# A change to a kernel

A Trainium2 kernel in raw Bass. Each change is traced through the code before it is run; then its result is given, and at the end why.

## The inputs

From the reference program:

~~~python
kernel_name = 'mk_sandwich_d1_jaxref_r8_f3b1ac'
~~~

The reference program's inputs, by name, type and shape:

~~~text
L0_attn_hidden_states: float32 [2, 512, 512]
L0_attn_in_proj_w: float32 [10304, 512]
L0_attn_conv_weight: float32 [6144, 4]
L0_attn_conv_bias: float32 [6144]
L0_attn_dt_bias: float32 [64]
L0_attn_A_log: float32 [64]
L0_attn_D: float32 [64]
L0_attn_norm_weight: float32 [4096]
L0_attn_out_proj_w: float32 [512, 4096]
L0_ffn_gate_q: int32 [1792, 512]
L0_ffn_gate_s: float32 [1792, 4]
L0_ffn_up_q: int32 [1792, 512]
L0_ffn_up_s: float32 [1792, 4]
L0_ffn_down_q: int32 [512, 1792]
L0_ffn_down_s: float32 [512, 14]
~~~

## The kernel

This version passes the check below. Parts that the changes do not touch are left out, as marked.

~~~python
from contextlib import ExitStack
import concourse.bass as bass
from concourse import mybir
F32 = mybir.dt.float32
F32R = mybir.dt.float32r
I32 = mybir.dt.int32
ALU = mybir.AluOpType
ACT = mybir.ActivationFunctionType
P = 128
DM = 512
NB, L = 2, 512
T = NB * L
NH, HD, NS = 64, 64, 128
NG = 8
HG = NH // NG
Q = 128
NC = L // Q
NT = T // Q
KT = DM // P
GW = HG * HD
CT = GW // P
NTILE = 2 + 2 * CT
NCONV = 2 + CT
TAPS = 4
NPAR = NCONV * (TAPS + 1) + 2 * CT
PD, PNW = NCONV * (TAPS + 1), NCONV * (TAPS + 1) + CT
FI = 1792
FT = FI // P
EPS = 1e-5
NU = NB * NG
DT, WE, CUM, DEC = range(4)
TILES = [(True, 0), (True, 1), (True, 2), (False, 0), (True, 3), (True, 4), (True, 5), (False, 1), (False, 2), (False, 3)]
BANKS = [0, 1, 2, 0, 1, 2, 0, 1, 2, 1]
ACC_SLOTS = [k % 2 if conv else None for conv, k in TILES]
ALL_CONV = 7
SLOTS = [([0], [1]), ([2, 3], [4]), ([5], [6, 7]), ([8], [9])]
SPLIT_AT = [1, 1, 2, 2, 3, 3, 4, 4, 5, 5]
ROUNDS = [[0, 1, 2], [3], [4], [5, 6]]
ROUND_AFTER = 6
def parts_of(rounds, after=False):
    for r in rounds:
        for p in (3, 2, 1, 0):
            if 0 <= r - p < NT and (r < ROUND_AFTER or (r > ROUND_AFTER or p == 3) == after):
                yield p, r - p
def tiles_up_to(n, conv):
    return sum(k == conv for k, _ in TILES[:n])
def last_user(n, same):
    back = [m for m in range(n) if same[m] == same[n]]
    return (back[-1], 0) if back else (max(m for m in range(NTILE) if same[m] == same[n]), 1)
def mixer_and_ffn(nc, x, win, wdt, wo, parg, hpar, consts, gu_q, gu_s, dn_q, dn_s, out):
    cum_dram = nc.dram_tensor("cum_dram", [NG, NT, HG * Q], F32, kind="Internal").ap()
    ecum_dram = nc.dram_tensor("ecum_dram", [NG, NT, 2, CT * Q], F32, kind="Internal").ap()
    with ExitStack() as ctx:
        def sem(name):
            return ctx.enter_context(nc.semaphore(name))
        def sb(name, shape, dt, scope=ctx):
            return scope.enter_context(nc.sbuf_tensor(name, shape, dt))
# ... lines 58 to 63 left out
        ln_ve = sb("ln_ve", [P, 32], F32)
        ln_rs = sb("ln_rs", [P, 32], F32)
        ln_sh = sb("ln_sh", [P, NT], F32)
        mhalf = sb("mhalf", [P, 1], F32)
        ident, tri, mask4, ones = (con[:, i, :] for i in range(4))
        mix = ExitStack()
        w_hi = sb("w_hi", [P, NTILE, KT, P], F32R, mix)
        w_lo = sb("w_lo", [P, NTILE, KT, P], F32R, mix)
        wo_hi = sb("wo_hi", [P, CT, DM], F32R, mix)
        wo_lo = sb("wo_lo", [P, CT, DM], F32R, mix)
        w_raw = sb("w_raw", [P, 2, KT * P], F32, mix)
        wo_raw = sb("wo_raw", [P, CT, DM], F32, mix)
        xc = sb("xc", [P, NB, NCONV, L], F32, mix)
        gate = sb("gate", [P, NB, CT, L], F32, mix)
        acc = sb("acc", [P, 2, L], F32, mix)
        th = sb("th", [P, L], F32, mix)
        cumb = sb("cumb", [P, 2, HG, Q], F32, mix)
        ecum = sb("ecum", [P, 2, CT, Q], F32, mix)
# ... lines 82 to 93 left out
        cur = sb("cur", [P, NB, 4, NC, HG], F32, mix)
        par = sb("par", [P, NG, NPAR], F32, mix)
        cpar = sb("cpar", [P, NB, NPAR], F32, mix)
        hp = sb("hp", [NH, 4], F32, mix)
        rms = sb("rms", [P, 2], F32, mix)
        mix.close()
        ffn = ExitStack()
        f_q = sb("f_q", [P, 2 * DM], I32, ffn)
        f_s = sb("f_s", [P, 2 * DM], F32, ffn)
        f_hi = sb("f_hi", [P, 2, 2 * DM], F32R, ffn)
        f_lo = sb("f_lo", [P, 2, 2 * DM], F32R, ffn)
        f_th = sb("f_th", [P, 2 * NB, L], F32, ffn)
        xin = sb("xin", [P, 4, DM], F32, ffn)
        h_hi = sb("h_hi", [P, FT, T], F32R, ffn)
        h_lo = sb("h_lo", [P, FT, T], F32R, ffn)
        ffn.close()
        bank = [ctx.enter_context(nc.psum_tensor(f"bank{i}", [P, DM], F32)) for i in range(8)]
        B_OP, B_XT, B_S, B_YD, B_YO = bank[3:8]
        s_x = [sem(f"s_x{t}") for t in range(NT)]
# ... lines 113 to 120 left out
        normed, xtp, xt_hi_done, xt_lo_done = (sem(n) for n in ("normed", "xtp", "xt_hi_done", "xt_lo_done"))
# ... lines 122 to 125 left out
        w_hi_done, w_lo_done, wo_hi_done, wo_lo_done = (
            sem(n) for n in ("w_hi_done", "w_lo_done", "wo_hi_done", "wo_lo_done"))
# ... lines 128 to 131 left out
        sm_done, bt_done, xdt_done, m_done, yl_done, t1_done, y_done, h_done, z_lo_done = (
            sem(n) for n in ("sm_done", "bt_done", "xdt_done", "m_done", "yl_done", "t1_done", "y_done",
                             "h_done", "z_lo_done"))
# ... lines 135 to 146 left out
        def wait(eng, s, n):
            if not isinstance(n, int) or n > 0:
                eng.wait_ge(s, n)
        def groups(eng, body):
            body(0)
            with eng.Fori(1, NG - 1) as g:
                body(g)
            body(NG - 1)
        def pairs(eng, body):
            body(0)
            with eng.Fori(1, FT // 2 - 1) as j:
                body(j)
            body(FT // 2 - 1)
        def following(b, c, u, more):
            return (b, c + 1, u) if c < NC - 1 else (1 - b, 0, u + 1) if more else None
        def half(i):
            return slice(i % 2 * DM, (i % 2 + 1) * DM)
        def x2_bank(t):
            return bank[t % 2 + t // NC * 6]
        def last_group(g):
            return isinstance(g, int) and g == NG - 1
        def steps(g):
            for b in range(NB):
                for c in range(NC):
                    more = not (b == NB - 1 and last_group(g))
                    yield b, c, g * NB + b, (g * NB + b) * NC + c, more, (g + b), 1 - b
        def wait_tile_read(eng, n, u):
            if TILES[n][0]:
                wait(eng, taps, u * NCONV + tiles_up_to(n + 1, True))
            else:
                wait(eng, xc_done, u * NTILE + n + 1)
        def cumb_loads(u, c):
            return u * (NC // 2) + c // 2 + 1
        def ecum_loads(u, c):
            return u + 1 if c == 2 else u * 2 + (c + 1) // 2
        def wait_y(eng, u, q, c):
            if c == 0:
                eng.wait_ge(yl_done, q + 1)
            else:
                eng.wait_ge(y_done, u * (NC - 1) + c)
# ... lines 187 to 196 left out
        def _(sp):
# ... lines 198 to 203 left out
            def load_w(g, n):
                wait(sp, w_hi_done, g * NTILE + n - 1)
                wait(sp, w_lo_done, g * NTILE + n - 1)
                sp.dma_start(w_raw[:, n % 2, :], win[g, :, n, :]).then_inc(s_raw[n % 2], 16)
            def load_wo(g):
                wait(sp, wo_lo_done, g * CT)
                sp.dma_start(wo_raw[:], wo[g]).then_inc(s_woraw, 16)
            def load_chunk(g, b, c, u, q):
                t = b * NC + c
                wait(sp, yd_done, q - 1)
                sp.dma_start(cumb[:, c % 2, :, :].rearrange("p h i -> p (h i)"),
                             cum_dram[g, t, :].unsqueeze(0).broadcast_to([P, HG * Q])).then_inc(s_cumb[c % 2], 16)
                if c > 0:
                    wait(sp, y_done, u * (NC - 1) + (0, 0, -1, 1)[c])
                    for par_ in range(2):
                        sp.dma_start(ecum[par_ * HD:(par_ + 1) * HD, c % 2, :, :].rearrange("p h i -> p (h i)"),
                                     ecum_dram[g, t, par_, :].unsqueeze(0).broadcast_to([HD, CT * Q])
                                     ).then_inc(s_ecum[c % 2], 16)
# ... lines 222 to 225 left out
            for g in range(NG):
                sp.dma_start(cum_dram[g].rearrange("t (h i) -> h t i", h=HG),
                             cum_h[g * HG:(g + 1) * HG, :].rearrange("h (t i) -> h t i", t=NT)).then_inc(s_scr, 16)
                for hh in range(2):
                    sp.dma_start(ecum_dram[g, :, hh, :].rearrange("t (h i) -> h t i", h=CT),
                                 ecum_h[g * HG + hh:(g + 1) * HG:2, :].rearrange("h (t i) -> h t i", t=NT)
                                 ).then_inc(s_scr, 16)
            sp.wait_ge(s_scr, 16 * 3 * NG)
            load_chunk(0, 0, 0, 0, 0)
            load_chunk(0, 0, 1, 0, 1)
            def body(g):
                for b, c, u, q, more, gn, bn in steps(g):
                    if c < NC - 2:
                        load_chunk(g, b, c + 2, u, q + 2)
                    elif more:
                        load_chunk(gn, bn, c + 2 - NC, u + 1, q + 2)
                    st = b * NC + c
                    if not last_group(g):
                        for n in range(NTILE):
                            if SPLIT_AT[n] == st + 1:
                                load_w(g + 1, n)
                        if st == 1:
                            load_wo(g + 1)
                    if not more and c == 0:
                        sp.wait_ge(ip_done, NU * NTILE)
                        for t in range(NB * 2):
                            load_x(t)
                        load_f(0)
            def load_x(t):
                wait(sp, x2tp, t - 3)
                sp.dma_start(xin[:, t % 4, :], x[t * P:(t + 1) * P, :]).then_inc(s_xin[t % 4], 16)
            def load_f(i):
                wait(sp, f_lo_done, i)
                sp.dma_start(f_q[:], gu_q[i]).then_inc(s_fq, 16)
                sp.dma_start(f_s[:], gu_s[i].unsqueeze(0).broadcast_to([P, 2 * DM])).then_inc(s_fs, 16)
            def load_down(i):
                wait(sp, f_lo_done, FT + max(i - 1, 0))
                w = half(i)
                sp.dma_start(f_q[:, w], dn_q[i]).then_inc(s_down[i % 2], 16)
                sp.dma_start(f_s[:, w], dn_s[i].unsqueeze(0).broadcast_to([P, DM])).then_inc(s_down[i % 2], 16)
# ... lines 266 to 277 left out
        def _(pe):
            pe.wait_ge(s_con, 16)
            for t in range(NT):
                pe.wait_ge(normed, t + 1)
                wait(pe, xt_lo_done, t - 1)
                for k in range(KT):
                    last = nc.tensor.transpose(bank[t % 2][:, k * P:(k + 1) * P], oacc[:, t, k * P:(k + 1) * P], ident)
                last.then_inc(xtp, 1)
            def split_product(o, l_hi, l_lo, r_hi, r_lo, first, final):
                nc.tensor.matmul(o, l_hi, r_hi, start=first, stop=False)
                nc.tensor.matmul(o, l_hi, r_lo, start=False, stop=False)
                return nc.tensor.matmul(o, l_lo, r_hi, start=False, stop=final)
            pe.wait_ge(wdt_split, 2)
            pe.wait_ge(xt_lo_done, NT)
            for b in range(NB):
                s = slice(b * L, (b + 1) * L)
# ... lines 294 to 297 left out
            def project(g, b, n, u):
                k0 = u * NTILE + n
                wait(pe, w_hi_done, g * NTILE + n + 1)
                wait(pe, w_lo_done, g * NTILE + n + 1)
                m, back = last_user(n, BANKS)
                wait_tile_read(pe, m, u - back)
                s = slice(b * L, (b + 1) * L)
                for k in range(KT):
                    last = split_product(bank[BANKS[n]][:], w_hi[:, n, k, :], w_lo[:, n, k, :],
                                         xT_hi[:, k, s], xT_lo[:, k, s], k == 0, k == KT - 1)
                last.then_inc(ip_done, 1)
# ... lines 309 to 316 left out
            pe.wait_ge(pre_dve, 8)
            nc.tensor.matmul(bank[6][:], tri, a_tok, start=True, stop=True).then_inc(pre_pe, 1)
            nc.tensor.matmul(bank[7][:], ones, a_tok, start=True, stop=True).then_inc(pre_pe, 1)
            project(0, 0, 3, 0)
            pe.wait_ge(pre_dve, 9)
# ... lines 322 to 327 left out
            def sum_squares(q):
                pe.wait_ge(ysum, q + 1)
                wait(pe, oacc_done, q)
                nc.tensor.matmul(B_OP[:, 0:1], ysq[:, 0:Q], ones[:, 0:1], start=True, stop=True).then_inc(ssq_done, 1)
            def out_project(g, q, changes):
                pe.wait_ge(z_hi_done, q + 1)
                pe.wait_ge(z_lo_done, q + 1)
                pe.wait_ge(wo_hi_done, (g + 1) * CT)
                pe.wait_ge(wo_lo_done, (g + 1) * CT)
                pe.wait_ge(h_done, changes)
                for k in range(CT):
                    last = split_product(B_OP[:], z_hi[:, k, :], z_lo[:, k, :], wo_hi[:, k, :], wo_lo[:, k, :],
                                         k == 0, k == CT - 1)
                last.then_inc(op_done, 1)
            def by_token(b, c, u, q):
                s = slice(c * Q, (c + 1) * Q)
                pe.wait_ge(xc_done, u * NTILE + ALL_CONV)
                wait(pe, sm_done, q)
                wait(pe, bt_done, q)
                nc.tensor.matmul(B_S[:, 0:Q], xc[:, b, 0, s], xc[:, b, 1, s], start=True, stop=True)
                nc.tensor.transpose(B_S[:, Q:2 * Q], xc[:, b, 0, s], ident).then_inc(st_done, 1)
                wait(pe, xdt_done, q)
                for k in range(CT):
                    last = nc.tensor.transpose(B_XT[:, k * P:(k + 1) * P], xc[:, b, 2 + k, s], ident)
                last.then_inc(xt_done, 1)
            by_token(0, 0, 0, 0)
            def body(g):
                for b, c, u, q, more, gn, bn in steps(g):
                    first = isinstance(q, int) and q == 0
                    if not first:
                        sum_squares(q - 1)
                    pe.wait_ge(m_done, q + 1)
                    pe.wait_ge(xdt_done, q + 1)
                    wait(pe, yl_done, q)
                    for h in range(HG):
# ... lines 363 to 374 left out
                    if c < NC - 1:
# ... lines 376 to 378 left out
                        nc.tensor.matmul(B_OP[:], btok[:], xw[:].rearrange("p h d -> p (h d)"),
                                         start=True, stop=True).then_inc(dh_done, 1)
                    if nxt := following(b, c, u, more):
                        by_token(*nxt, q + 1)
                    for n in SLOTS[c][0] if more else []:
                        project(gn, bn, n, u + 1)
                    if not first:
                        if c == NC - 1:
                            pe.wait_ge(ms_done, q)
                        out_project(g if b or c else g - 1, q - 1, u * (NC - 1) + min(c + 1, NC - 1))
                    for n in SLOTS[c][1] if more else []:
                        project(gn, bn, n, u + 1)
                    if not more:
                        for p, t in parts_of(ROUNDS[c]):
                            if p == 3:
                                transpose_x2(t)
            def transpose_x2(t):
                pe.wait_ge(x2n_done, t + 1)
                wait(pe, xt_lo_done, NT + t - 1)
                for k in range(KT):
                    last = nc.tensor.transpose(x2_bank(t)[:, k * P:(k + 1) * P], xin[:, t % 4, k * P:(k + 1) * P],
                                               ident)
                last.then_inc(x2tp, 1)
            groups(pe, body)
            sum_squares(NU * NC - 1)
            pe.wait_ge(ms_done, NU * NC)
            out_project(NG - 1, NU * NC - 1, NU * (NC - 1))
            def rest_of_x2(stop):
                for p, t in parts_of(range(ROUND_AFTER, NT + 3), True):
                    if p == 3 and stop - NC <= t < stop:
                        transpose_x2(t)
                pe.wait_ge(xt_lo_done, NT + stop)
            rest_of_x2(NC)
            def pair(j):
                for r in range(2):
                    i = j * 2 + r
                    pe.wait_ge(f_hi_done, i + 1)
                    pe.wait_ge(f_lo_done, i + 1)
                    for b in range(NB):
                        if isinstance(i, int) and i == 0 and b == 1:
                            rest_of_x2(NT)
                        wait(pe, hbuf_done, (i - 2) * NB + b + 1)
                        s = slice(b * L, (b + 1) * L)
                        for m, s_mm in ((0, g_mm), (1, u_mm)):
                            for k in range(KT):
                                w = slice(m * DM + k * P, m * DM + (k + 1) * P)
                                last = split_product(bank[4 * r + 2 * b + m][:], f_hi[:, r, w], f_lo[:, r, w],
                                                     xT_hi[:, k, s], xT_lo[:, k, s], k == 0, k == KT - 1)
                            last.then_inc(s_mm, 1)
            pairs(pe, pair)
            def down(i, t):
                tok = slice(t * P, (t + 1) * P)
                return split_product(bank[t][:], h_hi[:, i, tok], h_lo[:, i, tok], f_hi[:, i % 2, 0:DM],
                                     f_lo[:, i % 2, 0:DM], i == 0, i == FT - 1)
            def wait_down(i):
                pe.wait_ge(h_hi_done, (i + 1) * NB)
                pe.wait_ge(h_lo_done, (i + 1) * NB)
                pe.wait_ge(f_hi_done, FT + i + 1)
                pe.wait_ge(f_lo_done, FT + i + 1)
# ... lines 438 to 450 left out
        def _(act):
            act.wait_ge(s_wdt, 16)
            nc.scalar.activation(z_hi[:], wdt_raw, ACT.Copy).then_inc(wdt_split, 1)
            def split_w(g, n):
                act.wait_ge(s_raw[n % 2], (g * (NTILE // 2) + n // 2 + 1) * 16)
                wait(act, ip_done, ((g - 1) * NB + 1) * NTILE + n + 1)
                nc.scalar.activation(w_hi[:, n, :, :].rearrange("p k c -> p (k c)"), w_raw[:, n % 2, :], ACT.Copy
                                     ).then_inc(w_hi_done, 1)
# ... lines 459 to 472 left out
            def first_pass(n, b, u):
# ... lines 474 to 483 left out
                else:
                    wait(act, xc_done, u * NTILE + n)
                    nc.scalar.activation(th[:], bank[BANKS[n]][:], ACT.Tanh, scale=0.5).then_inc(th_done, 1)
            def second_pass(n, u):
                if TILES[n][0]:
                    act.wait_ge(taps, u * NCONV + tiles_up_to(n + 1, True))
                    wait(act, xc_done, u * NTILE + n)
                    nc.scalar.activation(th[:], acc[:, TILES[n][1] % 2, :], ACT.Tanh, scale=0.5).then_inc(th_done, 1)
            def slot(tiles, b, u):
                for n in tiles:
                    if n > 0:
                        second_pass(n - 1, u)
                    first_pass(n, b, u)
# ... lines 497 to 508 left out
            def decays(b, c, u, q):
                act.wait_ge(s_cumb[c % 2], cumb_loads(u, c) * 16)
                act.wait_ge(cur_done, u + 1)
                for h in range(HG):
                    last = nc.scalar.activation(cumb[:, c % 2, h, :], cumb[:, c % 2, h, :], ACT.Relu, scale=-1.0,
                                                bias=cur[:, b, CUM, c, h:h + 1])
                last.then_inc(diff_done, 1)
                act.wait_ge(diff_done, q + 1)
                nc.scalar.activation(cumb[:, c % 2, :, :], cumb[:, c % 2, :, :], ACT.Exp, scale=-1.0).then_inc(e_done, 1)
# ... lines 518 to 520 left out
            def body(g):
                for b, c, u, q, more, gn, bn in steps(g):
# ... lines 523 to 526 left out
                    wait(act, ssq_done, q)
                    nc.scalar.activation(ysq[:], ybuf[:].rearrange("p k i -> p (k i)"), ACT.Square).then_inc(sq_done, 1)
                    if not last_group(g):
                        for n in range(NTILE):
                            if SPLIT_AT[n] == b * NC + c:
                                split_w(g + 1, n)
                    act.wait_ge(z_done, q + 1)
                    wait(act, op_done, q)
                    nc.scalar.activation(z_hi[:], zbuf[:], ACT.Copy).then_inc(z_hi_done, 1)
                    slot(SLOTS[c][1] if more else [], bn, u + 1)
                    if b == 0 and c == 0:
                        act.wait_ge(cpar_done, u + 1)
                        wait(act, op_done, q)
                        act.wait_ge(s_woraw, (g + 1) * 16)
                        for k in range(CT):
                            nc.scalar.activation(wo_hi[:, k, :], wo_raw[:, k, :], ACT.Copy,
                                                 scale=cpar[:, b, PNW + k:PNW + k + 1]).then_inc(wo_hi_done, 1)
                    if not more:
                        for p, t in parts_of(ROUNDS[c]):
                            if p == 3:
                                copy_x2(t)
                        if c == 1:
                            split_f(0, 0)
            def copy_x2(t):
                act.wait_ge(x2tp, t + 1)
                nc.scalar.activation(xT_hi[:, :, t * P:(t + 1) * P], x2_bank(t)[:].rearrange("p (k i) -> p k i", k=KT),
                                     ACT.Copy).then_inc(xt_hi_done, 1)
            def split_f(i, slot_):
                act.wait_ge(f_w, i + 1)
                wait(act, u_mm, (i - 1) * NB)
                nc.scalar.activation(f_hi[:, slot_, :], f_s[:], ACT.Copy).then_inc(f_hi_done, 1)
            def split_down(i):
                act.wait_ge(f_w, FT + i + 1)
                if i > 1:
                    act.wait_ge(dn_mm, i - 1)
                else:
                    act.wait_ge(u_mm, (FT + i - 1) * NB)
                nc.scalar.activation(f_hi[:, i % 2, 0:DM], f_s[:, half(i)], ACT.Copy).then_inc(f_hi_done, 1)
            groups(act, body)
            for p, t in parts_of(range(ROUND_AFTER, NT + 3), True):
                if p == 3:
                    copy_x2(t)
            def pair(j):
                for r in range(2):
                    i = j * 2 + r
                    if isinstance(i, int) and i == FT - 1:
                        split_down(0)
                    else:
                        split_f(i + 1, 1 - r)
                    for b in range(NB):
                        act.wait_ge(g_mm, i * NB + b + 1)
                        wait(act, g_silu, (i - 1) * NB + b + 1)
                        nc.scalar.activation(f_th[:, b, :], bank[4 * r + 2 * b][:], ACT.Tanh, scale=0.5).then_inc(g_th, 1)
                    for b in range(NB):
                        act.wait_ge(hbuf_done, i * NB + b + 1)
                        nc.scalar.activation(h_hi[:, i, b * L:(b + 1) * L], f_th[:, 2 + b, :], ACT.Copy
                                             ).then_inc(h_hi_done, 1)
# ... lines 584 to 592 left out
        def _(pool):
            nc.gpsimd.memset(mhalf[:], -0.5).then_inc(const_set, 1)
            pool.wait_ge(const_set, 1)
            def power(k):
                pool.wait_ge(var_eps, k + 1)
                nc.gpsimd.tensor_tensor(ln_rs[:, k:k + 1], ln_ve[:, k:k + 1], mhalf[:], ALU.pow).then_inc(rstd, 1)
            def split_w(g, n):
                pool.wait_ge(w_hi_done, g * NTILE + n + 1)
                nc.gpsimd.tensor_tensor(w_lo[:, n, :, :].rearrange("p k c -> p (k c)"), w_raw[:, n % 2, :],
                                        w_hi[:, n, :, :].rearrange("p k c -> p (k c)").bitcast(F32), ALU.subtract
                                        ).then_inc(w_lo_done, 1)
# ... lines 604 to 609 left out
            def over(table, b, c):
                return cur[:, b, table, c, :].unsqueeze(2).broadcast_to([P, HG, HD])
            def skip_term(b, c, u, q):
                pool.wait_ge(xc_done, u * NTILE + ALL_CONV)
                pool.wait_ge(cpar_done, u + 1)
                wait(pool, sq_done, q)
                wait(pool, z_done, q)
                nc.gpsimd.tensor_tensor(ybuf[:], xc[:, b, 2:2 + CT, c * Q:(c + 1) * Q],
                                        cpar[:, b, PD:PD + CT].unsqueeze(2).broadcast_to([P, CT, Q]), ALU.mult
                                        ).then_inc(dx_done, 1)
            def state_terms(b, c, u, q):
                nd = u * (NC - 1) + c
                pool.wait_ge(cur_done, u + 1)
                if c < NC - 1:
                    pool.wait_ge(xdt_done, q + 1)
                    wait(pool, dh_done, nd)
                    nc.gpsimd.tensor_tensor(xw[:], xdt[:], over(WE, b, c), ALU.mult).then_inc(xw_done, 1)
                    if c > 0:
                        pool.wait_ge(h_done, nd)
                        nc.gpsimd.tensor_tensor(hdec[:], hst[:], over(DEC, b, c), ALU.mult).then_inc(hd_done, 1)
            def root(q):
                pool.wait_ge(ms_done, q + 1)
                wait(pool, oacc_done, q)
                nc.gpsimd.tensor_tensor(rms[:, 1:2], rms[:, 0:1], mhalf[:], ALU.pow).then_inc(r_done, 1)
            state_terms(0, 0, 0, 0)
            skip_term(0, 0, 0, 0)
            def body(g):
                for b, c, u, q, more, gn, bn in steps(g):
# ... lines 638 to 656 left out
                    wait(pool, op_done, q)
                    nc.gpsimd.tensor_tensor(z_lo[:], zbuf[:], z_hi[:].bitcast(F32), ALU.subtract).then_inc(z_lo_done, 1)
                    if not last_group(g):
                        for n in range(NTILE):
                            if SPLIT_AT[n] == b * NC + c:
                                split_w(g + 1, n)
                    if not more:
                        powers_x2(parts_of(ROUNDS[c]))
                        if c == 1:
                            split_f(0, 0, slice(0, 2 * DM))
            def powers_x2(parts):
                for p, t in parts:
                    if p < 2:
                        power(NT + 2 * t + p)
            def split_f(k, slot_, src):
                w = src.stop - src.start
                pool.wait_ge(f_hi_done, k + 1)
                nc.gpsimd.tensor_tensor(f_lo[:, slot_, 0:w], f_s[:, src], f_hi[:, slot_, 0:w].bitcast(F32), ALU.subtract
                                        ).then_inc(f_lo_done, 1)
            def add_residual(t):
                pool.wait_ge(fin_n, t + 1)
                nc.gpsimd.tensor_tensor(oacc[:, t, :], oacc[:, t, :], f_th[:, 0, :], ALU.add).then_inc(y_out[0], 1)
            groups(pool, body)
            root(NU * NC - 1)
            powers_x2(parts_of(range(ROUND_AFTER, NT + 3), True))
            with pool.Fori(0, FT // 2 - 1) as j:
                for r in range(2):
                    split_f(j * 2 + r + 1, 1 - r, slice(0, 2 * DM))
            split_f(FT - 1, 1, slice(0, 2 * DM))
            for i in range(FT):
                split_f(FT + i, i % 2, half(i))
            for t in range(NT):
                power(3 * NT + t)
# ... lines 690 to 692 left out
        def _(dve):
            def moments(k, src):
                nc.vector.bn_stats(ln_st[:, k, :], src).then_inc(stats, 1)
                dve.wait_ge(stats, k + 1)
                nc.vector.bn_aggr(ln_mv[:, k, :], ln_st[:, k, :]).then_inc(aggr, 1)
                dve.wait_ge(aggr, k + 1)
                nc.vector.tensor_scalar(ln_ve[:, k:k + 1], ln_mv[:, k, 1:2], EPS, None, ALU.add).then_inc(var_eps, 1)
            def normalize(k, dst, src):
                dve.wait_ge(rstd, k + 1)
                return nc.vector.tensor_scalar(dst, src, ln_mv[:, k, 0:1], ln_rs[:, k:k + 1], ALU.subtract, ALU.mult)
# ... lines 703 to 708 left out
            def copy_params(g, b, u):
                if not (isinstance(u, int) and u < 2):
                    q0 = (u - 1) * NC
                    dve.wait_ge(dx_done, q0)
                    dve.wait_ge(e_done, q0)
                    dve.wait_ge(xw_done, (u - 1) * (NC - 1))
                    dve.wait_ge(hd_done, (u - 1) * (NC - 2))
                    if b == 0:
                        dve.wait_ge(wo_hi_done, g * CT)
                if not (isinstance(u, int) and u == 0):
                    nc.vector.tensor_copy(cpar[:, b, :], par[:, g, :]).then_inc(cpar_done, 1)
                nc.vector.tensor_copy(cur[:, b, :, :, :].rearrange("p k c h -> p (k c h)"),
                                      tab[:, u, :, :, :].rearrange("p k c h -> p (k c h)")).then_inc(cur_done, 1)
            for t in range(NT):
                dve.wait_ge(xt_hi_done, t + 1)
                sl = slice(t * P, (t + 1) * P)
                nc.vector.tensor_tensor(xT_lo[:, :, sl], bank[t % 2][:].rearrange("p (k i) -> p k i", k=KT),
                                        xT_hi[:, :, sl].bitcast(F32), ALU.subtract).then_inc(xt_lo_done, 1)
            def first_use(n, b, u):
                conv, k = TILES[n]
# ... lines 729 to 742 left out
                else:
                    dve.wait_ge(th_done, u * NTILE + n + 1)
                    wait(dve, z_done, (u - 1) * NC)
                    nc.vector.scalar_tensor_tensor(out=gate[:, b, k, :], in0=th[:], scalar=1.0,
                                                   in1=bank[BANKS[n]][:], op0=ALU.add, op1=ALU.mult).then_inc(xc_done, 1)
            def second_use(n, b, u):
                conv, k = TILES[n]
                if conv:
                    dve.wait_ge(th_done, u * NTILE + n + 1)
                    wait(dve, dx_done, (u - 1) * NC)
                    wait(dve, yd_done, (u - 1) * NC)
                    wait(dve, yo_done, (u - 1) * (NC - 1))
                    nc.vector.scalar_tensor_tensor(out=xc[:, b, k, :], in0=th[:], scalar=1.0, in1=acc[:, k % 2, :],
                                                   op0=ALU.add, op1=ALU.mult).then_inc(xc_done, 1)
            def slot(tiles, b, u, before_last=None):
                for n in tiles:
                    if n > 0:
                        second_use(n - 1, b, u)
                    if before_last and n == tiles[-1]:
                        before_last()
                    first_use(n, b, u)
# ... lines 764 to 791 left out
            def by_unit(table, b):
                return tab[:, b::NB, table, :, :].rearrange("p g c h -> p c g h")
            def by_token(flat, b):
                return flat[:, b * (DM // 2):(b + 1) * (DM // 2)].rearrange("p (c g h) -> p c g h", c=NC, h=HG)
# ... lines 796 to 800 left out
            dve.wait_ge(pre_pe, 2)
            nc.vector.tensor_copy(a_tok, bank[5][:]).then_inc(pre_dve, 1)
            slot([1], 0, 0)
            dve.wait_ge(pre_pe, 3)
            nc.vector.tensor_copy(cum_tok, bank[6][:]).then_inc(pre_dve, 1)
            dve.wait_ge(pre_pe, 4)
            dve.wait_ge(pre_dve, 9)
            nc.vector.tensor_tensor(diff_tok, bank[7][:], cum_tok, ALU.subtract).then_inc(pre_dve, 1)
            for b in range(NB):
                last = nc.vector.tensor_copy(by_unit(CUM, b), by_token(cum_tok, b))
# ... lines 811 to 813 left out
            for k in range(2):
                nc.vector.tensor_copy(cum_h[:, k * 4 * P:(k + 1) * 4 * P], bank[4 + k][0:NH, :]).then_inc(pre_dve, 1)
            dve.wait_ge(pre_act, 4)
            for b in range(NB):
# ... lines 818 to 827 left out
            def mean_square(q):
                dve.wait_ge(ssq_done, q + 1)
                wait(dve, r_done, q)
                nc.vector.tensor_scalar(rms[:, 0:1], B_OP[:, 0:1], 1.0 / GW, EPS, ALU.mult, ALU.add
                                        ).then_inc(ms_done, 1)
            def gather_out(g, t, q):
                dve.wait_ge(op_done, q + 1)
                dve.wait_ge(r_done, q + 1)
                if isinstance(g, int) and g == 0:
                    nc.vector.tensor_scalar(oacc[:, t, :], B_OP[:], rms[:, 1:2], None, ALU.mult).then_inc(oacc_done, 1)
                else:
                    nc.vector.scalar_tensor_tensor(out=oacc[:, t, :], in0=B_OP[:], scalar=rms[:, 1:2], in1=oacc[:, t, :],
                                                   op0=ALU.mult, op1=ALU.add).then_inc(oacc_done, 1)
            def matrix(b, c, u, q):
# ... lines 842 to 850 left out
                nc.vector.tensor_tensor(xdt[:], B_XT[:].rearrange("p (h d) -> p h d", h=HG),
                                        cur[:, b, DT, c, :].unsqueeze(2).broadcast_to([P, HG, HD]), ALU.mult
                                        ).then_inc(xdt_done, 1)
                dve.wait_ge(e_done, q + 1)
                dve.wait_ge(sm_done, q + 1)
# ... lines 856 to 858 left out
            def body(g):
                for b, c, u, q, more, gn, bn in steps(g):
# ... lines 861 to 874 left out
                    if c < NC - 1:
# ... lines 876 to 880 left out
                        else:
                            dve.wait_ge(hd_done, u * (NC - 2) + c)
                            nc.vector.tensor_tensor(hflat, B_OP[:], hdec[:].rearrange("p h d -> p (h d)"), ALU.add
                                                    ).then_inc(h_done, 1)
                    if nxt := following(b, c, u, more):
                        matrix(*nxt, q + 1)
                    if c == 0 and more:
                        copy_params(gn, bn, u + 1)
                    slot(SLOTS[c][0] if more else [], bn, u + 1)
                    if not first:
                        gather_out(g if b or c else g - 1, (b * NC + c - 1) % NT, q - 1)
                    if more:
                        slot(SLOTS[c][1], bn, u + 1, lambda: mean_square(q))
                    else:
                        mean_square(q)
                        if c == 1:
                            dequant(0)
                        for p, t in parts_of(ROUNDS[c]):
                            x2_part(p, t)
                    if b == 0 and c == 0:
                        for k in range(CT):
                            dve.wait_ge(wo_hi_done, g * CT + k + 1)
                            nc.vector.scalar_tensor_tensor(out=wo_lo[:, k, :], in0=wo_raw[:, k, :],
                                                           scalar=cpar[:, b, PNW + k:PNW + k + 1],
                                                           in1=wo_hi[:, k, :].bitcast(F32), op0=ALU.mult,
                                                           op1=ALU.subtract).then_inc(wo_lo_done, 1)
            def x2_part(p, t):
                k = NT + 2 * t
                if p == 0:
                    dve.wait_ge(oacc_done, NU * NC - NT + t + 1)
                    moments(k, oacc[:, t, :])
                elif p == 1:
                    normalize(k, oacc[:, t, :], oacc[:, t, :]).then_inc(ln1, 1)
                    dve.wait_ge(ln1, t + 1)
                    dve.wait_ge(s_xin[t % 4], (t // 4 + 1) * 16)
                    nc.vector.tensor_tensor(oacc[:, t, :], oacc[:, t, :], xin[:, t % 4, :], ALU.add).then_inc(x2_done, 1)
                    dve.wait_ge(x2_done, t + 1)
                    moments(k + 1, oacc[:, t, :])
                elif p == 2:
                    normalize(k + 1, xin[:, t % 4, :], oacc[:, t, :]).then_inc(x2n_done, 1)
                else:
                    dve.wait_ge(xt_hi_done, NT + t + 1)
                    sl = slice(t * P, (t + 1) * P)
                    nc.vector.tensor_tensor(xT_lo[:, :, sl], x2_bank(t)[:].rearrange("p (k i) -> p k i", k=KT),
                                            xT_hi[:, :, sl].bitcast(F32), ALU.subtract).then_inc(xt_lo_done, 1)
            def dequant(i):
                dve.wait_ge(s_fq, (i + 1) * 16)
                dve.wait_ge(s_fs, (i + 1) * 16)
                nc.vector.tensor_tensor(f_s[:], f_q[:], f_s[:], ALU.mult).then_inc(f_w, 1)
            def dequant_down(i):
                dve.wait_ge(s_down[i % 2], (i // 2 + 1) * 32)
                nc.vector.scalar_tensor_tensor(out=f_s[:, half(i)], in0=f_q[:, half(i)], scalar=0.5, in1=f_s[:, half(i)],
                                               op0=ALU.mult, op1=ALU.mult).then_inc(f_w, 1)
            groups(dve, body)
            gather_out(NG - 1, NT - 1, NU * NC - 1)
            for p, t in parts_of(range(ROUND_AFTER, NT + 3), True):
                x2_part(p, t)
            def pair(j):
                for r in range(2):
                    i = j * 2 + r
                    if isinstance(i, int) and i == FT - 1:
                        dequant_down(0)
                    else:
                        dequant(i + 1)
                    for b in range(NB):
                        n = i * NB + b
                        hb = f_th[:, 2 + b, :]
                        dve.wait_ge(g_th, n + 1)
                        wait(dve, h_hi_done, (i - 1) * NB + b + 1)
                        wait(dve, h_lo_done, (i - 1) * NB + b + 1)
                        nc.vector.scalar_tensor_tensor(out=hb, in0=f_th[:, b, :], scalar=1.0,
                                                       in1=bank[4 * r + 2 * b][:], op0=ALU.add, op1=ALU.mult
                                                       ).then_inc(g_silu, 1)
                        dve.wait_ge(u_mm, n + 1)
                        dve.wait_ge(g_silu, n + 1)
                        nc.vector.tensor_tensor(hb, bank[4 * r + 2 * b + 1][:], hb, ALU.mult).then_inc(hbuf_done, 1)
                        dve.wait_ge(h_hi_done, n + 1)
                        hs = (slice(None), i, slice(b * L, (b + 1) * L))
                        nc.vector.tensor_tensor(h_lo[hs], hb, h_hi[hs].bitcast(F32), ALU.subtract).then_inc(h_lo_done, 1)
# ... lines 960 to 962 left out
            def shift(t):
                k = 3 * NT + t
                dve.wait_ge(rstd, k + 1)
                nc.vector.scalar_tensor_tensor(out=ln_sh[:, t:t + 1], in0=ln_mv[:, k, 0:1], scalar=-1.0, in1=ln_rs[:, k:k + 1],
                                               op0=ALU.mult, op1=ALU.mult).then_inc(shift_done, 1)
            def add_residual(t):
                dve.wait_ge(fin_n, t + 1)
                nc.vector.tensor_tensor(oacc[:, t, :], oacc[:, t, :], f_th[:, 1, :], ALU.add).then_inc(y_out[1], 1)
# ... lines 971 to 985 left out
    def tiles(rows, n):
        return rows.reshape(NG, n, P, KT, P).transpose(0, 4, 1, 3, 2)
# ... lines 988 to 996 left out
    def by_partition(v, n):
        return v.reshape(NG, n, P, -1).transpose(2, 0, 1, 3).reshape(P, NG, -1)
# ... lines 999 to 1020 left out
def kernel(**inputs):
# ... lines 1022 to 1026 left out
    for name, v in lay_out({k: np.asarray(v) for k, v in inputs.items()}).items():
        v = np.ascontiguousarray(v)
        arrays[f"in_{name}"] = v
        args[name] = nc.dram_tensor(f"in_{name}", v.shape, mybir.dt.from_np(v.dtype), kind="ExternalInput").ap()
    out = nc.dram_tensor("out_0", (T, DM), F32, kind="ExternalOutput").ap()
# ... lines 1032 to 1035 left out
~~~

## The check

Each version is built for the chip and then run in the instruction-level simulator with its race detector on. The run must end, and the outputs must be finite and agree with the reference within bounds. A version can fail by a data race, a semaphore race, a deadlock, NaN or inf, wrong values, a read of memory that it has not written, or a refusal by the build. The simulator fills memory that was never written with NaN and refuses most reads of bytes that still belong to an earlier tile.

## Change 1, to the kernel above

~~~diff
--- before.py
+++ after.py
@@ -35,13 +35,9 @@
 ALL_CONV = 7
 SLOTS = [([0], [1]), ([2, 3], [4]), ([5], [6, 7]), ([8], [9])]
 SPLIT_AT = [1, 1, 2, 2, 3, 3, 4, 4, 5, 5]
-ROUNDS = [[0, 1, 2], [3], [4], [5, 6]]
-ROUND_AFTER = 6
-def parts_of(rounds, after=False):
-    for r in rounds:
-        for p in (3, 2, 1, 0):
-            if 0 <= r - p < NT and (r < ROUND_AFTER or (r > ROUND_AFTER or p == 3) == after):
-                yield p, r - p
+AFTER = 2 * NC - 1
+def tiles_in_part(p, rounds):
+    return [r - p for r in rounds if 0 <= r - p < NT]
 def tiles_up_to(n, conv):
     return sum(k == conv for k, _ in TILES[:n])
 def last_user(n, same):
@@ -67,12 +63,12 @@
         mhalf = sb("mhalf", [P, 1], F32)
         ident, tri, mask4, ones = (con[:, i, :] for i in range(4))
         mix = ExitStack()
+        wo_raw = sb("wo_raw", [P, CT, DM], F32, mix)
         w_hi = sb("w_hi", [P, NTILE, KT, P], F32R, mix)
         w_lo = sb("w_lo", [P, NTILE, KT, P], F32R, mix)
         wo_hi = sb("wo_hi", [P, CT, DM], F32R, mix)
         wo_lo = sb("wo_lo", [P, CT, DM], F32R, mix)
         w_raw = sb("w_raw", [P, 2, KT * P], F32, mix)
-        wo_raw = sb("wo_raw", [P, CT, DM], F32, mix)
         xc = sb("xc", [P, NB, NCONV, L], F32, mix)
         gate = sb("gate", [P, NB, CT, L], F32, mix)
         acc = sb("acc", [P, 2, L], F32, mix)
@@ -98,12 +94,12 @@
         rms = sb("rms", [P, 2], F32, mix)
         mix.close()
         ffn = ExitStack()
+        xin = sb("xin", [P, 4, DM], F32, ffn)
         f_q = sb("f_q", [P, 2 * DM], I32, ffn)
         f_s = sb("f_s", [P, 2 * DM], F32, ffn)
         f_hi = sb("f_hi", [P, 2, 2 * DM], F32R, ffn)
         f_lo = sb("f_lo", [P, 2, 2 * DM], F32R, ffn)
         f_th = sb("f_th", [P, 2 * NB, L], F32, ffn)
-        xin = sb("xin", [P, 4, DM], F32, ffn)
         h_hi = sb("h_hi", [P, FT, T], F32R, ffn)
         h_lo = sb("h_lo", [P, FT, T], F32R, ffn)
         ffn.close()
@@ -162,7 +158,7 @@
         def half(i):
             return slice(i % 2 * DM, (i % 2 + 1) * DM)
         def x2_bank(t):
-            return bank[t % 2 + t // NC * 6]
+            return B_XT if t < NC else bank[6 + t % 2]
         def last_group(g):
             return isinstance(g, int) and g == NG - 1
         def steps(g):
@@ -246,10 +242,12 @@
                                 load_w(g + 1, n)
                         if st == 1:
                             load_wo(g + 1)
-                    if not more and c == 0:
+                    elif st == 1:
+                        sp.wait_ge(wo_lo_done, NG * CT)
+                        for t in range(4):
+                            load_x(t)
+                    elif st == NC:
                         sp.wait_ge(ip_done, NU * NTILE)
-                        for t in range(NB * 2):
-                            load_x(t)
                         load_f(0)
             def load_x(t):
                 wait(sp, x2tp, t - 3)
@@ -347,6 +345,8 @@
                 nc.tensor.matmul(B_S[:, 0:Q], xc[:, b, 0, s], xc[:, b, 1, s], start=True, stop=True)
                 nc.tensor.transpose(B_S[:, Q:2 * Q], xc[:, b, 0, s], ident).then_inc(st_done, 1)
                 wait(pe, xdt_done, q)
+                if more_x2 := tiles_in_part(3, [c + NC - 3] if isinstance(u, int) and u == NU - 1 else []):
+                    pe.wait_ge(xt_lo_done, NT + more_x2[0] + 1)
                 for k in range(CT):
                     last = nc.tensor.transpose(B_XT[:, k * P:(k + 1) * P], xc[:, b, 2 + k, s], ident)
                 last.then_inc(xt_done, 1)
@@ -382,19 +382,21 @@
                         by_token(*nxt, q + 1)
                     for n in SLOTS[c][0] if more else []:
                         project(gn, bn, n, u + 1)
+                    if last_group(g):
+                        for t in tiles_in_part(3, [b * NC + c - 1]):
+                            transpose_x2(t, min(q + 2, NU * NC))
                     if not first:
                         if c == NC - 1:
                             pe.wait_ge(ms_done, q)
                         out_project(g if b or c else g - 1, q - 1, u * (NC - 1) + min(c + 1, NC - 1))
                     for n in SLOTS[c][1] if more else []:
                         project(gn, bn, n, u + 1)
-                    if not more:
-                        for p, t in parts_of(ROUNDS[c]):
-                            if p == 3:
-                                transpose_x2(t)
-            def transpose_x2(t):
+            def transpose_x2(t, steps_used):
                 pe.wait_ge(x2n_done, t + 1)
-                wait(pe, xt_lo_done, NT + t - 1)
+                if t < NC:
+                    pe.wait_ge(xdt_done, steps_used)
+                else:
+                    pe.wait_ge(xt_lo_done, NT + t - 1)
                 for k in range(KT):
                     last = nc.tensor.transpose(x2_bank(t)[:, k * P:(k + 1) * P], xin[:, t % 4, k * P:(k + 1) * P],
                                                ident)
@@ -403,12 +405,7 @@
             sum_squares(NU * NC - 1)
             pe.wait_ge(ms_done, NU * NC)
             out_project(NG - 1, NU * NC - 1, NU * (NC - 1))
-            def rest_of_x2(stop):
-                for p, t in parts_of(range(ROUND_AFTER, NT + 3), True):
-                    if p == 3 and stop - NC <= t < stop:
-                        transpose_x2(t)
-                pe.wait_ge(xt_lo_done, NT + stop)
-            rest_of_x2(NC)
+            pe.wait_ge(xt_lo_done, NT + NC)
             def pair(j):
                 for r in range(2):
                     i = j * 2 + r
@@ -416,7 +413,9 @@
                     pe.wait_ge(f_lo_done, i + 1)
                     for b in range(NB):
                         if isinstance(i, int) and i == 0 and b == 1:
-                            rest_of_x2(NT)
+                            for t in range(NC, NT):
+                                transpose_x2(t, NU * NC)
+                            pe.wait_ge(xt_lo_done, 2 * NT)
                         wait(pe, hbuf_done, (i - 2) * NB + b + 1)
                         s = slice(b * L, (b + 1) * L)
                         for m, s_mm in ((0, g_mm), (1, u_mm)):
@@ -530,6 +529,9 @@
                         for n in range(NTILE):
                             if SPLIT_AT[n] == b * NC + c:
                                 split_w(g + 1, n)
+                    if last_group(g):
+                        for t in tiles_in_part(3, [b * NC + c - 1]):
+                            copy_x2(t)
                     act.wait_ge(z_done, q + 1)
                     wait(act, op_done, q)
                     nc.scalar.activation(z_hi[:], zbuf[:], ACT.Copy).then_inc(z_hi_done, 1)
@@ -541,12 +543,8 @@
                         for k in range(CT):
                             nc.scalar.activation(wo_hi[:, k, :], wo_raw[:, k, :], ACT.Copy,
                                                  scale=cpar[:, b, PNW + k:PNW + k + 1]).then_inc(wo_hi_done, 1)
-                    if not more:
-                        for p, t in parts_of(ROUNDS[c]):
-                            if p == 3:
-                                copy_x2(t)
-                        if c == 1:
-                            split_f(0, 0)
+                    if not more and c == 1:
+                        split_f(0, 0)
             def copy_x2(t):
                 act.wait_ge(x2tp, t + 1)
                 nc.scalar.activation(xT_hi[:, :, t * P:(t + 1) * P], x2_bank(t)[:].rearrange("p (k i) -> p k i", k=KT),
@@ -563,9 +561,8 @@
                     act.wait_ge(u_mm, (FT + i - 1) * NB)
                 nc.scalar.activation(f_hi[:, i % 2, 0:DM], f_s[:, half(i)], ACT.Copy).then_inc(f_hi_done, 1)
             groups(act, body)
-            for p, t in parts_of(range(ROUND_AFTER, NT + 3), True):
-                if p == 3:
-                    copy_x2(t)
+            for t in range(NC, NT):
+                copy_x2(t)
             def pair(j):
                 for r in range(2):
                     i = j * 2 + r
@@ -660,13 +657,13 @@
                         for n in range(NTILE):
                             if SPLIT_AT[n] == b * NC + c:
                                 split_w(g + 1, n)
-                    if not more:
-                        powers_x2(parts_of(ROUNDS[c]))
-                        if c == 1:
-                            split_f(0, 0, slice(0, 2 * DM))
-            def powers_x2(parts):
-                for p, t in parts:
-                    if p < 2:
+                    if last_group(g):
+                        powers_x2(b * NC + c - 1)
+                    if not more and c == 1:
+                        split_f(0, 0, slice(0, 2 * DM))
+            def powers_x2(r):
+                for p in (1, 0):
+                    for t in tiles_in_part(p, [r]):
                         power(NT + 2 * t + p)
             def split_f(k, slot_, src):
                 w = src.stop - src.start
@@ -678,7 +675,8 @@
                 nc.gpsimd.tensor_tensor(oacc[:, t, :], oacc[:, t, :], f_th[:, 0, :], ALU.add).then_inc(y_out[0], 1)
             groups(pool, body)
             root(NU * NC - 1)
-            powers_x2(parts_of(range(ROUND_AFTER, NT + 3), True))
+            for r in range(AFTER, NT + 1):
+                powers_x2(r)
             with pool.Fori(0, FT // 2 - 1) as j:
                 for r in range(2):
                     split_f(j * 2 + r + 1, 1 - r, slice(0, 2 * DM))
@@ -887,16 +885,21 @@
                     if c == 0 and more:
                         copy_params(gn, bn, u + 1)
                     slot(SLOTS[c][0] if more else [], bn, u + 1)
+                    if last_group(g):
+                        for p in (3, 2, 1):
+                            for t in tiles_in_part(p, [b * NC + c - 1]):
+                                x2_part(p, t)
                     if not first:
                         gather_out(g if b or c else g - 1, (b * NC + c - 1) % NT, q - 1)
+                    if last_group(g):
+                        for t in tiles_in_part(0, [b * NC + c - 1]):
+                            x2_part(0, t)
                     if more:
                         slot(SLOTS[c][1], bn, u + 1, lambda: mean_square(q))
                     else:
                         mean_square(q)
                         if c == 1:
                             dequant(0)
-                        for p, t in parts_of(ROUNDS[c]):
-                            x2_part(p, t)
                     if b == 0 and c == 0:
                         for k in range(CT):
                             dve.wait_ge(wo_hi_done, g * CT + k + 1)
@@ -933,8 +936,10 @@
                                                op0=ALU.mult, op1=ALU.mult).then_inc(f_w, 1)
             groups(dve, body)
             gather_out(NG - 1, NT - 1, NU * NC - 1)
-            for p, t in parts_of(range(ROUND_AFTER, NT + 3), True):
-                x2_part(p, t)
+            for r in range(AFTER, NT + 3):
+                for p in (3, 2, 1, 0):
+                    for t in tiles_in_part(p, [r]):
+                        x2_part(p, t)
             def pair(j):
                 for r in range(2):
                     i = j * 2 + r
~~~

### Trace

1. The diff in order.
 - `ROUNDS`/`parts_of` give way to `AFTER = 2*NC-1 = 7` and `tiles_in_part(p, rounds)`.
 - SBUF: `wo_raw` moves to the front of `mix`; `xin` to the front of `ffn`.
 - `x2_bank`: t<4 uses `B_XT` (bank[4]); t≥4 uses bank[6+t%2].
 - SP: `load_x(0..3)` at st 1 of the last group after `wo_lo_done >= NG*CT`; `load_f(0)` at st 4 after `ip_done`.
 - PE: an extra wait in `by_token`; `transpose_x2(t, steps_used)` inside the last group's steps; tiles 4..7 inside `pair`.
 - ACT, Pool, DVE: the same parts per step with r = st-1, and tails after the groups.

2. Constants: HG=8, GW=512, CT=4, NTILE=10, NC=4, NT=8, NU=16. In the last group st=0..7, q=56+st, and r=st-1 runs -1..6. In-loop: part 3 has t=r-3, so t=0..3 at st 4..7; part 2 t=0..4 at st 3..7; part 1 t=0..5 at st 2..7; part 0 t=0..6 at st 1..7. Tails run r=7..10 on DVE: r=7 gives parts 3:t4, 2:t5, 1:t6, 0:t7; r=8: t5, t6, t7; r=9: t6, t7; r=10: t7. Every part is covered once. ACT's tail copies 4..7; PE transposes 4..7. Pool's tail is r=7 (p1:t6, p0:t7) and r=8 (p1:t7). Counts agree.

3. SBUF overlay. `wo_raw` is CT*DM*4 = 8192 bytes; `xin` is 4*512*4 = 8192 bytes. Both are first in stacks opened at the same level, so they share the same bytes. The other `ffn` buffers keep their order but now begin after `xin`: f_q at 8192 (4 KiB), f_s 12288 (4 KiB), f_hi 16384 (8 KiB), f_lo 24576 (8 KiB), f_th 32768 (8 KiB), ending at 40960. w_hi starts at 8192 with 10*4*128*4 = 20480 bytes, to 28672; w_lo runs to 49152. So everything from f_q to f_th lies over w_hi and w_lo. h_hi is 14*1024*4 = 57344, from 40960 to 98304; it crosses w_lo, wo_hi (49152–57344), wo_lo (–65536), w_raw (–69632), xc and the start of gate. Totals are unchanged by reordering.

4. Is `xin` loaded too early over `wo_raw`? The last `load_wo` is `load_wo(NG-1)`, at st 1 of group NG-2. Its readers are ACT's `wo_hi` split and DVE's `wo_lo`, at b==0, c==0 of group 7. `wo_lo_done` reaches NG*CT=32 only after group 7's four ops, each behind `wo_hi_done >= g*CT+k+1`. Thus `sp.wait_ge(wo_lo_done, NG * CT)` covers both readers. Are the counts right? `load_wo(g)` waits `g*CT` in the same scheme, which the DVE loop satisfies. `load_x(0..3)`'s own wait `t-3` is at most 0.

5. Does SP's early wait cycle? At st 1 SP has already issued the chunk for st 3 and then waits for DVE's st 0 work. That needs chunks 0, 1 only. No cycle. For `load_f(0)` at st 4: `ip_done >= 160` means all projections are complete, the last of them at st 3 by PE (b=0, c=3, `SLOTS[3]`, for unit 15). Is the condition equal to the earlier one? `not more and c == 0` was b=1, c=0, as before: `more` is false only when b==1 in the last group. So `elif st == NC` is the same place. f_q and f_s cover w_hi at 8192–16384, free of PE readers. Pool's w_lo split reads w_hi, but PE's projection waits for w_lo_done, so it is finished.

6. The later loads `load_x(4..7)` and `load_f` sit in omitted SP lines 266–277; they are untouched. `load_x(4)` needs `x2tp >= 1`, met at st 4. Their order against `load_f(1)` is unseen. If load_x(4..7) comes first, x2tp reaches 4 at PE's st 7, before pair; tile 7 needs `x2tp>=4`. No cycle there. DVE's part 1 for t=4 now sits in-loop at st 6 and t=5 at st 7: it waits `s_xin[0] >= 32`. SP finishes its body after its last `load_chunk` work; SP's body at st 4..7 has no `load_chunk` when c<2? At st 4, 5 it loads chunks 6, 7, with `yd_done >= q+1` style waits: `load_chunk(...q+2)` waits yd_done q+1. At st 5, q=61, it waits yd_done ≥ 62, i.e. step 61 done. Then the body ends and load_x(4), (5) can issue, needing x2tp 1 and 2, done at PE st 4 and 5. DVE at st 6 waiting on it is no cycle. In the old version, part 1 of t=4 came at r=5, also st 7, so the tail loads were already in use in the loop.

7. Does xin slot reuse hold? x2_part 2 of t=4 writes `xin[:, 0]` after the DMA it waited for; `load_x(4)` waits x2tp 1, PE's read of slot 0. The DVE add reading slot 0 for tile 0 precedes its own part 2 write, which precedes x2n_done and x2tp. Closed.

8. Bank 4 in PE order. At step q, by_token(q+1) transposes into B_XT, and matrix(q+1) on DVE reads it and increments xdt_done to q+2. Then `transpose_x2(t, min(q+2, 64))` waits xdt_done ≥ q+2, so bank 4 is free. At st 7, q=63, there is no by_token; min gives 64, met by matrix for q=63. DVE order at each step: matrix(q+1) precedes x2_part(3,t), which waits ACT's copy, which waits x2tp. PE's x2n_done ≥ t+1 needs part 2 at the previous step (st 3 for t=0). No cycle.

9. Next by_token into B_XT: called at st for step st+1 with u=15, c the next step's c. After transpose of t=0 at st 4 (b=1, c=0), by_token at st 5 writes for c=2: `c+NC-3` = 3, giving `tiles_in_part(3,[3])` = [0], wait xt_lo_done ≥ 9. That is tile 0. At st 4 the by_token for c=1: r=2, empty; right, since no x2 transpose has run. At st 6, c=3: r=4, tile 1, wait 10. Tile 2 is at st 6, tile 3 at st 7. Tile 3 at st 7: does it wait for tile 2's readers? `transpose_x2(3)` has t<NC, so its branch waits xdt_done ≥ 64 and not xt_lo_done. At st 7 `following` gives None, so no by_token and no xt_lo_done wait. xdt_done 64 comes from matrix(63), at DVE's st 6, which precedes x2_part(3,2) in DVE order. So that wait does not cover tile 2's read of bank 4.

10. Does another wait cover it? In PE's st 7 before the transpose: `sum_squares(q-1=62)` waits ysum 63 and oacc_done 62; m_done ≥ 64, xdt_done ≥ 64, yl_done 63. Then transpose_x2(3) waits `x2n_done >= 4`, from DVE part 2 of t=3. DVE's st 6 runs `for p in (3, 2, 1)`: part 3 of t=2 (reads bank 4), then part 2 of t=3 (`x2n_done` → 4). The Trainium skill's PSUM page says VectorE's queue is strict FIFO, and its VectorE page says a next op does not start until the pipe empties. So x2n_done 4 follows the read of bank 4; ACT's read of tile 2 precedes it through `xt_hi_done >= NT+t+1`. Step 9's gap closes by this chain rather than by a direct wait.

11. Tiles 4..7. Banks 6 and 7 were B_YD and B_YO. PE first waits `ssq`-side `ysum >= 64`, out_project(63) and xt_lo_done ≥ 12, which is DVE's st 7 part 3; tile 4 also waits x2n_done 5. The exact last B_YD/B_YO reads are in left-out lines; `z_hi_done >= 64` in out_project depends on the finished y. Tile 5 waits xt_lo 12 and uses the other bank; tile 6 waits 13, tile 4 read; tile 7 waits 14. Pair r=0 uses banks 0..3, and r=1 uses 4..7 only after `xt_lo_done >= 16`.

12. xT overwritten early? `copy_x2(0)` at st 4 waits x2tp 1, whose PE transpose follows the last projection (st 3) on PE, where matmuls complete in program order. No projection reads xT after that until `pair`, which waits xt_lo 12 for b=0 and 16 for b=1.

13. Moments order. `var_eps`, `rstd` and `stats` are counted by k. Round r issues part 1 (k = 2r+7), then part 0 (k = 2r+8): r=0 gives 8; r=1 gives 9, 10; r=6 gives 19, 20; r=7 gives 21, 22; r=8 gives 23. Pool's `for p in (1, 0)` gives the same order. Counts match on both engines.

14. `oacc` readiness: part 0 at st waits oacc_done ≥ 57+t with t=st-1. gather_out(q-1) just before it at st makes oacc_done = 56+st = 57+t. Met without a cycle; it is group 7's last accumulation into that tile.

15. Deadlock through a step, say st 5. PE by_token(62) waits xt_lo 9, made at DVE st 4 after matrix(61); ACT's copy at st 4 sits before its `z_done` wait and needs only PE's st 4 transpose. PE's tile 1 transpose needs x2n 2 from DVE st 4, whose rstd 12 comes from Pool's st 3 end. Pool's st 3 end needs z_hi(59), behind `op_done >= 59`, out_project(58) at PE st 3, before any of these. At st 5 Pool's part 0 power needs gather_out(60), whose op_done follows PE's transpose. Every edge points to an earlier step or earlier place.

16. Left-out lines: parts of `body` and the SP tail loading xin 4..7 cannot be checked; no printed line conflicts with them.

17. Weighing: coverage, counts, overlay and bank 4 reuse all close. The riskiest access is PE's tile 3 transpose into bank 4, closed by `pe.wait_ge(x2n_done, t + 1)` with DVE's part order 3, 2, 1. The forecast is a pass, with residual doubt on left-out lines.

Verdict before the run: it passes the check (chance of passing: 83 in 100).

### Result

The version passed the check.

## Why change 1 passed

A near version deadlocked:

~~~text
DeadlockException: Deadlock detected!
simulate(): machine quiescent with 14 timeline(s) still parked — deadlock:
  Core 0: DVE waits for PE, PE waits for DVE.
  The program has branches, so an instruction said to be still to come may never run.
  Core 0: DVE is stuck at I-7317 (EventSemaphore, just before kernel.py:849): xt_done (Sem148) is 61 and must be >= 62. PE I-2693 (Matmult, kernel.py:351) would add 1, but comes 3 instructions after I-2690, where PE is stuck; 2 more instructions would add to it.
[cut]
~~~

From that version to this one:

~~~diff
--- before.py
+++ after.py
@@ -346,5 +346,5 @@
                 nc.tensor.transpose(B_S[:, Q:2 * Q], xc[:, b, 0, s], ident).then_inc(st_done, 1)
                 wait(pe, xdt_done, q)
-                if more_x2 := tiles_in_part(3, [c + NC - 2] if isinstance(u, int) and u == NU - 1 else []):
+                if more_x2 := tiles_in_part(3, [c + NC - 3] if isinstance(u, int) and u == NU - 1 else []):
                     pe.wait_ge(xt_lo_done, NT + more_x2[0] + 1)
                 for k in range(CT):
~~~

The easiest place to break is bank 4 (`B_XT`), shared by the mixer's `by_token` and x2 tiles 0 to 3. In each step PE issues `by_token` for the next step before `transpose_x2`. With `c` the next step's chunk, `by_token` may therefore wait only for the tile transposed one step earlier.

The line `tiles_in_part(3, [c + NC - 3] ...)` gives that. At step 4 `by_token` has c=1, r=2, hence no tile. At step 5, c=2 gives tile 0 (`xt_lo_done` 9), transposed at step 4. At step 6, c=3 gives tile 1 (10).

The near version's `c + NC - 2` gives tile 0 already at step 4. PE then waits for `xt_lo_done` 9. DVE makes that in `x2_part(3, 0)`, after ACT's copy of `transpose_x2(0)`, which stands later on PE's own queue.

The message fits. DVE has `xt_done` 61 and needs 62, the count from `by_token` for step index 61, issued at index 60, which is step 4. PE I-2693 would add it, three instructions after I-2690. Four transposes make the first of them I-2690, the likely holder of the wait.

The rule comes from the code and the message: an in-order queue must not wait for a result that depends on its own later instruction.

The trace in hindsight. Step 9 decided it, with step 15's walk for cycles: at step 4 "r=2, empty", and each later `by_token` waits for a tile already transposed.

Step 10 is too strong where it says "a next op does not start until the pipe empties" with no limit. The Vector page adds that "A next op that is not held starts earlier" and that the DRAIN is not a data-visibility fence. The ordering then rests on DVE's strict FIFO, with `x2n_done` 4 coming from an operation queued after tile 2's read.

Steps 6, 8 and 11 leaned on left-out SP, `matrix` and bank 6/7 reader lines; the pass settles those for the simulator only. A chip was not run.

To carry over. When a transpose is moved into a bank shared inside a pipelined loop, check for each added wait that the tile it names was issued earlier on the waiting engine's own queue, counting with the index the callee receives, here the next step's `c`.
